# A change to a kernel

A Trainium2 kernel in raw Bass. Each change is traced through the code before it is run; then its result is given, and at the end why.

## The inputs

The reference program's inputs, by name, type and shape:

~~~text
L0_attn_x: float32 [16, 1024, 256]
L0_attn_W_omega: float32 [256, 256]
L0_attn_b_omega: float32 [256]
L0_attn_log_scale: float32 [256]
L0_attn_ln_gamma: float32 [1024]
L0_attn_ln_beta: float32 [1024]
L0_attn_W1: float32 [512, 1024]
L0_attn_b1: float32 [512]
L0_attn_W2: float32 [256, 512]
L0_attn_b2: float32 [256]
L0_ffn_W1: float32 [1024, 256]
L0_ffn_b1: float32 [1024]
L0_ffn_W2: float32 [256, 1024]
L0_ffn_b2: float32 [256]
~~~

## The kernel

This version passes the check below. Parts that the changes do not touch are left out, as marked.

~~~python
from contextlib import ExitStack
import concourse.bass as bass
from concourse import mybir
ALU = mybir.AluOpType
ACT = mybir.ActivationFunctionType
AX = mybir.AxisListType
F32 = mybir.dt.float32
F16 = mybir.dt.float16
BF16 = mybir.dt.bfloat16
U32 = mybir.dt.uint32
ABSMAX = bass.bass_isa.ReduceOp.absmax
P = 128
# ... lines 13 to 20 left out
def phase_mixer_layer(nc, x, w_omega, b_omega, log_scale, ln_gamma, ln_beta, w1, b1, w2, b2,
                      f_w1, f_b1, f_w2, f_b2, pos_table, out):
    BATCH, SEQ, D = x.shape
    E1, C = w1.shape
    F = f_w1.shape[0]
    CH = 512
    NT = CH // P
    CHUNKS = BATCH * SEQ // CH
    KD, KC, KE, KF = D // P, C // P, E1 // P, F // P
    PER_SEQ = SEQ // CH
    assert PER_SEQ == 2 and KD == 2 and C == 4 * D and KE == 4 and KF == 8
    SLOTS = 4
# ... lines 33 to 36 left out
    with ctx:
        def sb(name, shape, dt=F32):
            return ctx.enter_context(nc.sbuf_tensor(name, shape, dt))
        def sem(name):
            return ctx.enter_context(nc.semaphore(name))
# ... lines 42 to 48 left out
        wo_hi = sb("wo_hi", [P, KD, D], F16)
        wo_lo = sb("wo_lo", [P, KD, D], F16)
        w1_hi = sb("w1_hi", [P, KC, E1], F16)
        w1_lo = sb("w1_lo", [P, KC, E1], F16)
        w2_hi = sb("w2_hi", [P, KE, D], F16)
        w2_lo = sb("w2_lo", [P, KE, D], F16)
        fw1_t = sb("fw1_t", [P, KD, F], F16)
        fw2_t = sb("fw2_t", [P, KF, D], F16)
# ... lines 57 to 68 left out
        fb1 = sb("fb1", [P, KF])
        relu_bias = sb("relu_bias", [P, KF])
# ... lines 71 to 89 left out
        xs = sb("xs", [P, NT, D])
        xs2 = sb("xs2", [P, NT, D])
# ... lines 92 to 97 left out
        sq1 = sb("sq1", [P, 2, NT])
        lean1 = sb("lean1", [P, 2, NT])
        lean2 = sb("lean2", [P, NT])
        bn2 = sb("bn2", [P, NT, 6])
        mv2 = sb("mv2", [P, NT, 2])
        ve2 = sb("ve2", [P, NT])
        rs2 = sb("rs2", [P, NT])
        cmu = sb("cmu", [P, NT])
        cmu2 = sb("cmu2", [P, NT])
        csq = sb("csq", [P, NT])
        cvar = sb("cvar", [P, NT])
# ... lines 109 to 116 stand in the diff
        sn = sb("sn", [P, KD, CH])
        cs = sb("cs", [P, KD, CH])
        cmr = sb("cmr", [P, KD, CH])
        cmi = sb("cmi", [P, KD, CH])
        mr = sb("mr", [P, KD, CH])
        mi = sb("mi", [P, KD, CH])
        mr_carry = sb("mr_carry", [P, KD, 1])
        mi_carry = sb("mi_carry", [P, KD, 1])
        rr = sb("rr", [P, KD, CH])
        ri = sb("ri", [P, KD, CH])
        qa = sb("qa", [P, KD, CH])
        qb = sb("qb", [P, KD, CH])
        sqr = sb("sqr", [P, KD, CH])
        rb = sb("rb", [P, CH])
        q_hi = sqr[:, 1, 0:CH // 2].bitcast(F16)
        q_lo = sqr[:, 1, CH // 2:CH].bitcast(F16)
# ... lines 133 to 138 stand in the diff
        minus_down = rows2[:, 0, 1].bitcast(BF16).rearrange("p (i q) -> p i q", q=P)
        KB = 256
        arena = sb("arena", [P, 64 * KB])
        ch = arena[:, 0:16 * KB].bitcast(F16).rearrange("p (b k n) -> p b k n", b=2, k=KC)
        cl = arena[:, 16 * KB:32 * KB].bitcast(F16).rearrange("p (b k n) -> p b k n", b=2, k=KC)
        z = arena[:, 32 * KB:40 * KB].rearrange("p (k n) -> p k n", k=KE)
        gh = arena[:, 40 * KB:44 * KB].bitcast(F16).rearrange("p (k n) -> p k n", k=KE)
        gl = arena[:, 44 * KB:48 * KB].bitcast(F16).rearrange("p (k n) -> p k n", k=KE)
        rf = arena[:, 48 * KB:56 * KB].rearrange("p (k n) -> p k n", k=SLOTS)
        rh = arena[:, 56 * KB:60 * KB].bitcast(F16).rearrange("p (k n) -> p k n", k=SLOTS)
        rl = arena[:, 60 * KB:64 * KB].bitcast(F16).rearrange("p (k n) -> p k n", k=SLOTS)
# ... lines 150 to 157 left out
        fw1_in = arena[:, 56 * KB:64 * KB].rearrange("p (m d) -> p m d", m=KF)
        fw1_signs = x1[:, :, :, :].rearrange("p b t d -> p (b t d)").bitcast(F16)\
            .rearrange("p (s m d) -> p s m d", s=2, m=KF)
        fw2_signs = arena[:, 56 * KB:64 * KB].bitcast(F16).rearrange("p (s m f) -> p s m f", s=2, m=KD)
        w2_in = xs2[:, :, :].rearrange("p t d -> p (t d)").rearrange("p (m f) -> p m f", m=KD)
        wo_in = h2.rearrange("p k n -> p (k n)").bitcast(F32).rearrange("p (m d) -> p m d", m=KD)
        bias_cols = l2.rearrange("p k n -> p (k n)").bitcast(F32).rearrange("p (i q) -> p i q", q=P)
        ps = ctx.enter_context(nc.psum_tensor("ps", [P, 8, CH], F32))
# ... lines 166 to 208 left out
        rs1_done, xs_done, gain_done = sem("rs1_done"), sem("xs_done"), sem("gain_done")
# ... lines 210 to 212 left out
        t1_done, xf_done, xh_done, xl_done = sem("t1_done"), sem("xf_done"), sem("xh_done"), sem("xl_done")
        omega_done, u_done, y_done = sem("omega_done"), sem("u_done"), sem("y_done")
        ycarry_done, turn_done, frac_done = sem("ycarry_done"), sem("turn_done"), sem("frac_done")
        abs_done, sin_done, cos_done = sem("abs_done"), sem("sin_done"), sem("cos_done")
        cmr_done, cmi_done = sem("cmr_done"), sem("cmi_done")
        sumr_done, sumi_done = sem("sumr_done"), sem("sumi_done")
# ... lines 219 to 225 left out
        qh_done, ql_done = sem("qh_done"), sem("ql_done")
        stats_done, cmu_done, cmu2_done = sem("stats_done"), sem("cmu_done"), sem("cmu2_done")
        csq_done, cvar_done, cve_done, crs_done = sem("csq_done"), sem("cvar_done"), sem("cve_done"), sem("crs_done")
        spread_done, rbs_done = sem("spread_done"), sem("rbs_done")
        w1_done = [sem(f"w1_done{m}") for m in range(KE)]
        z_done = [sem(f"z_done{m}") for m in range(KE)]
        g_done = [sem(f"g_done{m}") for m in range(KE)]
        gh_done = [sem(f"gh_done{m}") for m in range(KE)]
        gl_done = [sem(f"gl_done{m}") for m in range(KE)]
        w2_done, x1_done = sem("w2_done"), sem("x1_done")
        bn2_done, mv2_done, ve2_done = sem("bn2_done"), sem("mv2_done"), sem("ve2_done")
# ... lines 237 to 247 stand in the diff
                self.eng, self.even, self.held = eng, even, {}
                if not isinstance(even, int):
                    for plus in range(7):
                        self.value(1, plus)
                    for plus in (0, 16, 32, 48):
                        self.value(8, plus)
            def value(self, times, plus):
                if isinstance(self.even, int):
                    return times * self.even + plus
                if (times, plus) not in self.held:
                    self.held[times, plus] = self.eng.snap(self.eng.to_reg(self.even * times + plus))
                return self.held[times, plus]
        class Step:
            def __init__(self, counts, odd):
                self.counts, self.odd = counts, odd
            def chunk(self, ahead):
                c = Chunk(self.counts, self.odd + ahead)
                return c if c.exists() else None
        class Chunk:
            def __init__(self, counts, more):
                self.counts, self.more = counts, more
                self.index = counts.even + more
                self.b = more % 2
            def exists(self):
                return not isinstance(self.index, int) or 0 <= self.index < CHUNKS
        def wait(eng, s, value):
            if not isinstance(value, int) or value > 0:
                eng.wait_ge(s, value)
        def need(eng, s, c, back=0):
            wait(eng, s, c.counts.value(1, c.more + 1 - back))
        def need_dma(eng, pair, c, back=0):
# ... lines 279 to 288 stand in the diff
            for s in range(first, CHUNKS):
                step(Step(Counts(eng, s - s % 2), s % 2))
        groups = [([(wo_in, e, k) for k in range(KD) for e in range(KD)],
                   wo_hi[:, :, :].rearrange("p k e -> p (k e)"), wo_lo[:, :, :].rearrange("p k e -> p (k e)"), 0)]
        for k in range(KC):
            groups.append(([(w1_halves[m // 2], m % 2, k) for m in range(KE)], w1_hi[:, k, :], w1_lo[:, k, :], 1))
        for k in range(0, KE, 2):
            groups.append(([(w2_in, e, k + i) for i in range(2) for e in range(KD)],
                           w2_hi[:, k:k + 2, :].rearrange("p k e -> p (k e)"),
                           w2_lo[:, k:k + 2, :].rearrange("p k e -> p (k e)"), 2))
        W1_GROUPS = range(1, 1 + KC)
# ... lines 300 to 307 left out
        for k in range(0, KF, 2):
# ... lines 309 to 314 left out
        def group_out(eng, n):
            if n == 0:
                eng.wait_ge(p_wo_lo, 1)
            elif n < BIAS_GROUP:
                eng.wait_ge(p_lo, n)
            else:
                eng.wait_ge(p_plain, n - BIAS_GROUP + 1)
        def first_chunks(eng):
            return [Chunk(Counts(eng, 0), more) for more in range(2)]
        def prepared(eng):
            eng.wait_ge(p_lo, len(W1_GROUPS))
            eng.wait_ge(p_scales, 3)
            eng.wait_ge(p_thr, 1)
            eng.wait_ge(p_tab, 16)
        block = ctx.enter_context(nc.Block())
        @block.sync
        def _(sp):
            sp.dma_start(wo_in, w_omega.rearrange("(m p) d -> p m d", p=P)).then_inc(p_wo, 16)
            sp.dma_start(x_rows[:, 0], x_v[0]).then_inc(x_loaded[0], 16)
            for vector, src in ((b1_raw, b1), (fb1, f_b1)):
                sp.dma_start(vector[:, :], src.rearrange("(m p) -> p m", p=P),
                             allow_slow_non_contiguous=True).then_inc(p_vec, 16)
            sp.dma_start(pos_rsqrt[:, :], pos_table[0].partition_broadcast(P)).then_inc(p_pos, 16)
            for i, src in enumerate((b2, f_b2)):
                sp.dma_start(bias_cols_in[:, i], src.rearrange("(m p) -> p m", p=P),
                             allow_slow_non_contiguous=True).then_inc(p_vec, 16)
            sp.dma_start(x_rows[:, 1], x_v[1]).then_inc(x_loaded[1], 16)
            sp.dma_start(fw1_in, f_w1.rearrange("(m p) d -> p m d", p=P)).then_inc(p_fw1, 16)
            sp.dma_start(fw2_in, f_w2.rearrange("(m p) f -> p m f", p=P)).then_inc(p_fw2, 16)
            sp.dma_start(pos_inv[:, :], pos_table[1].partition_broadcast(P)).then_inc(p_tab, 16)
            def step(s):
                if c := s.chunk(0):
                    need(sp, x1_done, c)
                    sp.dma_start(out_v[c.index], x1[:, c.b]).then_inc(stored[c.b], 16)
                if c := s.chunk(4):
                    need(sp, scaled_done, c, 2)
                    sp.dma_start(x_rows[:, c.b], x_v[c.index]).then_inc(x_loaded[c.b], 16)
                if c := s.chunk(0):
                    need(sp, h2_done, c)
                    need(sp, l2_done, c)
                    need_block(sp, f1_done, KF - 1, c, 1)
                    sp.sem_inc(turn2_begun, 1)
# ... lines 357 to 362 stand in the diff
                sp.wait_ge(added[i], 16 * (CHUNKS // 2))
        @block.gpsimd
        def _(pool):
            pool.memset(ident[:, :], 0.0).then_inc(p_zero, 1)
            pool.wait_ge(p_zero, 1)
            pool.affine_select(out=ident[:, :], in_=ident[:, :], compare_op=ALU.not_equal, fill=1.0, base=0,
                               pattern=[[-1, P]], channel_multiplier=1).then_inc(p_ident, 1)
            pool.memset(e_base[:, :], 2.718281828459045).then_inc(p_const, 1)
            pool.memset(minus_half[:, :], -0.5).then_inc(p_const, 1)
            pool.memset(one_half[:, :], 0.5).then_inc(p_const, 1)
            pool.wait_ge(p_const, 3)
# ... lines 374 to 376 left out
            def retrieve(c):
                need(pool, ra_done, c)
                need(pool, qa_done, c)
                pool.dma_start(rr[:, :, :], qa[:, :, :], accum_op=ALU.add).then_inc(rr_done, 16)
                need(pool, rb_done, c)
                need(pool, qb_done, c)
                pool.dma_start(ri[:, :, :], qb[:, :, :], accum_op=ALU.add).then_inc(ri_done, 16)
            def output_sum(c):
                need(pool, out_done, c)
                pool.dma_start(out_v[c.index], x1[:, c.b], accum_op=ALU.add).then_inc(added[c.b], 16)
# ... lines 387 to 393 left out
            def step(s):
                before, now, nxt, ahead, far = s.chunk(-1), s.chunk(0), s.chunk(1), s.chunk(2), s.chunk(3)
# ... lines 396 to 401 left out
                if far:
                    inverse_std_1(far)
# ... lines 404 to 409 left out
            def square_sums(c):
                need(pool, sqr_done, c)
                need(pool, sqi_done, c)
                need(pool, cl_done[3], c)
                pool.tensor_tensor(sqr[:, :, :], sqr[:, :, :], turn[:, :, :], ALU.add).then_inc(q2_done, 1)
                need(pool, q2_done, c)
                pool.tensor_tensor(sqr[:, 0], sqr[:, 0], sqr[:, 1], ALU.add).then_inc(q_done, 1)
            def square_lo(c, after):
                if after:
                    need(pool, frac_done, after)
                need(pool, q_done, c)
                need(pool, qh_done, c)
                pool.tensor_tensor(q_lo, sqr[:, 0], q_hi, ALU.subtract).then_inc(ql_done, 1)
# ... lines 423 to 428 stand in the diff
            pool.wait_ge(p_om, 32)
            pool.tensor_tensor(exp_ls[:, :], e_base[:, :], lscale[:, :], ALU.pow).then_inc(p_exp, 1)
            inverse_std_1(first)
            pool.wait_ge(p_root, 1)
            pool.tensor_tensor(mags_all[:, 1:2], mags_all[:, 1:2], one_half[:, :], ALU.pow).then_inc(p_max, 1)
            inverse_std_1(second)
            product_imag_sin(first)
            retrieve(first)
            square_sums(first)
            prepared(pool)
            run(pool, step, -1)
            output_sum(Chunk(Counts(pool, CHUNKS - 2), 1))
        @block.scalar
        def _(act):
            for vector, src in ((b_om, b_omega), (lscale, log_scale)):
                act.dma_start(vector[:, :], src.rearrange("(m p) -> p m", p=P),
                              allow_slow_non_contiguous=True).then_inc(p_om, 16)
            act.dma_start(gamma_rows, ln_gamma.partition_broadcast(P)).then_inc(p_w1, 16)
            act.dma_start(w1_in, w1.rearrange("(m p) c -> p m c", p=P)).then_inc(p_w1, 16)
            act.dma_start(beta_rows, ln_beta.partition_broadcast(P)).then_inc(p_w1, 16)
            act.dma_start(w2_in, w2.rearrange("(m p) f -> p m f", p=P)).then_inc(p_w2, 16)
            def base_scaled(c):
                need(act, gain_done, c)
                need(act, x1_done, c, 2)
                for j in range(NT):
                    last = act.activation(base[:, c.b, j], x_rows[:, c.b, j], ACT.Identity,
# ... lines 455 to 461 stand in the diff
                                          scale=rs1[:, c.b, j:j + 1], bias=lean1[:, c.b, j:j + 1])
                last.then_inc(xs_done, 1)
# ... lines 464 to 469 stand in the diff
                                          scale=rs2[:, j:j + 1], bias=lean2[:, j:j + 1])
                last.then_inc(xs2_done, 1)
            def whole_turns(c):
                need(act, y_done, c)
                need(act, q2_done, c, 1)
                act.activation(turn[:, :, :], ph[:, :, :], ACT.Identity, bias=rounder[:, 0:1]).then_inc(turn_done, 1)
            def output(c):
                need_block(act, f2_done, KF - 1, c)
                need(act, xs2_done, c)
                need_dma(act, stored, c)
# ... lines 480 to 485 left out
            def cosine(c):
# ... lines 487 to 489 left out
                act.activation(cs[:, :, :], turn[:, :, :], ACT.Sin, scale=-TWO_PI,
                               bias=half_pi[:, 0:1]).then_inc(cos_done, 1)
            def context_hi(c, part, src):
                need(act, w1_done[KE - 1], c, 2)
                act.copy(ch[:, c.b, 2 * part:2 * part + 2], src).then_inc(ch_done[part], 1)
            def modulated_hi(c):
                need(act, cmr_done, c)
                context_hi(c, 0, cmr[:, :, :])
                need(act, cmi_done, c)
# ... lines 499 to 508 left out
            def sums_hi(c):
                need(act, q_done, c)
                act.copy(q_hi, sqr[:, 0]).then_inc(qh_done, 1)
            def square_imag(c):
                need(act, mi_done, c)
                need(act, cos_done, c)
                act.activation(turn[:, :, :], mi[:, :, :], ACT.Square, scale=SQUARE_SCALE).then_inc(sqi_done, 1)
            def spread_out(c):
                need(act, spread_done, c)
                need(act, z_done[KE - 1], c, 1)
                act.copy(rb[:, :], ps[:, 2]).then_inc(rbs_done, 1)
            def gelu(c, m):
                need(act, z_done[m], c)
                act.activation(z[:, m], z[:, m], ACT.Gelu, scale=z_down[:, 0:1], bias=b1_full[:, m:m + 1])\
                   .then_inc(g_done[m], 1)
            def gelu_hi(c, m):
# ... lines 525 to 530 stand in the diff
                act.copy(rows2[:, :, 0], xs2[:, :, :]).then_inc(h2_done, 1)
            def first_turned(c):
                need(act, t1_done, c)
                need(act, cmr_done, c, 1)
                need(act, cmi_done, c, 1)
# ... lines 536 to 542 stand in the diff
                    need_block(act, rl_done, m - SLOTS, c)
# ... lines 544 to 557 stand in the diff
                    sums_hi(nxt)
                if before:
                    output(before)
                if ahead:
                    whole_turns(ahead)
                    base_scaled(ahead)
                    sine(ahead)
                if now:
                    normalise_2(now)
                if ahead:
                    cosine(ahead)
                if nxt and not now:
                    for n in W2_GROUPS:
                        group_hi(n)
                    for n in W2_GROUPS:
                        group_lo(n)
                    group_hi(BIAS_GROUP)
                if now:
                    second_hi(now)
                if ahead:
# ... lines 578 to 583 stand in the diff
                    gelu(nxt, 1)
                    gelu_hi(nxt, 0)
                    gelu(nxt, 2)
                    gelu_hi(nxt, 1)
                if now:
                    relu(now, 0)
                if nxt:
                    gelu_hi(nxt, 2)
                if nxt and not now:
                    gelu(nxt, 3)
                    gelu_hi(nxt, 3)
# ... lines 595 to 599 left out
                    relu(now, 2)
                    relu_hi(now, 1)
                    relu_hi(now, 2)
                if nxt and now:
                    gelu(nxt, 3)
                if now:
                    relu(now, 3)
                    relu_hi(now, 3)
                if nxt and now:
                    gelu_hi(nxt, 3)
                if now:
# ... lines 611 to 623 stand in the diff
                    square_imag(ahead)
                    retrieved_hi(ahead)
                if now:
                    relu_hi(now, 6)
                    relu_hi(now, 7)
                if ahead:
                    square_real(ahead)
                if far:
                    act.activation(idle_sine[:, :], half_pi[:, 0:1], ACT.Sin)
            def group_hi(n):
                tiles, hi, lo, scale = groups[n]
                act.wait_ge(p_turned, n + 1)
                if lo is None:
                    act.copy(hi, ps[:, group_banks[n], :]).then_inc(p_plain, 1)
# ... lines 638 to 658 left out
            first_turned(first)
            first_hi(first)
# ... lines 661 to 665 left out
            for m in range(KE):
                act.activation(w1_gamma[m], w1_gamma[m], ACT.Identity,
                               bias=minus_mean[:, m:m + 1]).then_inc(p_fold, 1)
# ... lines 669 to 686 left out
            first_turned(second)
            first_hi(second)
# ... lines 689 to 692 left out
            square_real(first)
            square_imag(first)
            retrieved_hi(first)
            base_scaled(first)
            act.activation(idle_sine[:, :], half_pi[:, 0:1], ACT.Sin)
            prepared(act)
            run(act, step, -1)
            output(Chunk(Counts(act, CHUNKS - 2), 1))
        @block.tensor
        def _(pe):
            pe.wait_ge(p_ident, 1)
# ... lines 704 to 718 stand in the diff
                        last = pe.matmul(ps[:, 2 + e], w[:, k, e * P:(e + 1) * P], a[:, k],
                                         start=(i == 0), stop=(i == len(passes) - 1))
                last.then_inc(omega_done, 1)
            def context_stats(c, after):
                for part in range(4):
                    need(pe, ch_done[part], c)
                    need(pe, cl_done[part], c)
                if after:
                    need(pe, u_done, after)
                for j in range(NT):
                    halves = [(a, k) for k in range(KC) for a in (ch, cl)]
# ... lines 730 to 744 left out
            def hidden(c, m):
                if m < 2:
                    need(pe, x1_done, c, 1)
                else:
                    need_block(pe, relu_done, KF - 4 + m, c, 2)
# ... lines 750 to 757 left out
                last.then_inc(w1_done[m], 1)
            def ffn_in(c, m, after):
                if m == 0:
                    need_turned(pe, c)
                    if isinstance(c.index, int) and c.index == 0:
                        pe.wait_ge(p_plain, 1 + len(SIGN_GROUPS))
                if m >= KE:
                    need_block(pe, relu_done, m - KE, c)
                elif after:
                    need(pe, z_done[m], after)
                passes = [(a, k) for k in range(KD) for a in (h2, l2)]
# ... lines 769 to 775 stand in the diff
                    for j in range(NT):
                        pe.matmul(ps_rows_a[:, j], ones_h[:, :], bias_row[:, 1], start=(j % 2 == 0), stop=False,
                                  skip_group_check=True)
                need_block(pe, rh_done, m, c)
                need_block(pe, rl_done, m, c)
                for j in range(NT):
                    for a in (rh, rl):
# ... lines 783 to 789 stand in the diff
                    need_block(pe, relu_done, KE + 1, before)
                if not before:
                    pe.wait_ge(p_lo, W2_GROUPS[-1])
                    pe.wait_ge(p_plain, 1)
                for m in range(KE):
                    need(pe, gh_done[m], c)
                    need(pe, gl_done[m], c)
                for j in range(NT):
                    pe.matmul(ps_rows_b[:, j], ones_h[:, :], bias_row[:, 0], start=True, stop=False)
                    passes = [(a, w, m) for m in range(KE) for a, w in ((gh, w2_hi), (gh, w2_lo), (gl, w2_hi))]
                    for i, (a, w, m) in enumerate(passes):
# ... lines 801 to 803 left out
            def step(s):
                now, nxt, ahead, far = s.chunk(0), s.chunk(1), s.chunk(2), s.chunk(3)
# ... lines 806 to 811 left out
                    context_stats(nxt, ahead)
                    if not now:
                        for n in W2_GROUPS:
                            less_hi(n)
                        turn_group(BIAS_GROUP)
                if nxt:
                    hidden(nxt, 2)
                    spread(nxt)
                    hidden(nxt, 3)
                for m in range(KF):
                    if now:
# ... lines 823 to 830 stand in the diff
                if nxt:
                    mixer_out(nxt, now)
                if far:
                    omega(far)
                if now:
                    for m in range(KF - LAG, KF):
                        ffn_out(now, m)
            def bank_free(n):
                used = [i for i in range(n) if group_banks[i] == group_banks[n]]
                if used:
                    group_out(pe, used[-1])
# ... lines 842 to 882 left out
            first_transposes(first)
# ... lines 884 to 891 left out
            first_transposes(second)
# ... lines 893 to 906 left out
        def _(dve):
# ... lines 908 to 916 left out
            def statistics_1(c):
# ... lines 918 to 929 left out
                dve.tensor_scalar(ve1[:, :], mv1[:, c.b, :, 1], EPS, LN_SCALE ** -2, ALU.add, ALU.mult)\
# ... lines 931 to 936 left out
            def gains_1(c):
                need(dve, rs1_done, c)
                need(dve, scaled_done, c, 2)
                need(dve, xs_done, c, 2)
                dve.scalar_tensor_tensor(out=lean1[:, c.b], in0=rs1[:, c.b], scalar=-1.0,
                                         in1=mv1[:, c.b, :, 0], op0=ALU.mult, op1=ALU.mult).then_inc(lean1_done, 1)
                dve.tensor_scalar(gain1[:, c.b], rs1[:, c.b], 1.0 / LN_SCALE, 1.0, ALU.mult, ALU.add)
                dve.scalar_tensor_tensor(out=shift1[:, c.b], in0=rs1[:, c.b], scalar=-1.0 / LN_SCALE,
                                         in1=mv1[:, c.b, :, 0], op0=ALU.mult, op1=ALU.mult).then_inc(gain_done, 1)
            def unit_squares(c):
                need(dve, rs1_done, c)
                need(dve, csq_done, c, 2)
                dve.scalar_tensor_tensor(out=sq1[:, c.b], in0=rs1[:, c.b], scalar=float(D),
                                         in1=mv1[:, c.b, :, 1], op0=ALU.mult, op1=ALU.mult).then_inc(sq1a_done, 1)
                need(dve, sq1a_done, c)
                dve.tensor_tensor(sq1[:, c.b], sq1[:, c.b], rs1[:, c.b], ALU.mult).then_inc(sq1_done, 1)
# ... lines 953 to 959 stand in the diff
                need(dve, sin_done, c, 1)
                table = pos_rsqrt[:, c.b * CH:(c.b + 1) * CH]
                for k in range(KD):
                    last = dve.scalar_tensor_tensor(out=ph[:, k], in0=ps[:, 2 + k], scalar=om_bias[:, k:k + 1],
                                                    in1=table, op0=ALU.add, op1=ALU.mult)
                last.then_inc(u_done, 1)
            def phase_sums(c):
                need(dve, u_done, c)
                if c.b:
                    need(dve, ycarry_done, c)
                for k in range(KD):
                    last = dve.tensor_tensor_scan(ph[:, k], ones[:, 0:1].to_broadcast([P, CH]), ph[:, k],
                                                  ph_carry[:, k] if c.b else 0.0, ALU.mult, ALU.add)
                last.then_inc(y_done, 1)
                if not c.b:
                    need(dve, y_done, c)
                    dve.tensor_copy(ph_carry[:, :, :], ph[:, :, CH - 1:CH]).then_inc(ycarry_done, 2)
            def fraction(c):
                need(dve, turn_done, c)
                if not c.b:
                    need(dve, ycarry_done, c, -1)
# ... lines 981 to 990 stand in the diff
            def sums_imag(c):
                need(dve, cmi_done, c)
                need(dve, sqi_done, c, 1)
                if c.b:
                    need(dve, icarry_done, c)
                for k in range(KD):
                    last = dve.tensor_tensor_scan(mi[:, k], ones[:, 0:1].to_broadcast([P, CH]), cmi[:, k],
                                                  mi_carry[:, k] if c.b else 0.0, ALU.mult, ALU.add)
                last.then_inc(sumi_done, 1)
                if not c.b:
                    need(dve, sumi_done, c)
                    dve.tensor_copy(mi_carry[:, :, :], mi[:, :, CH - 1:CH]).then_inc(icarry_done, 2)
            def sums_real(c):
                need(dve, cmr_done, c)
                if c.b:
                    need(dve, rcarry_done, c)
                for k in range(KD):
                    last = dve.tensor_tensor_scan(mr[:, k], ones[:, 0:1].to_broadcast([P, CH]), cmr[:, k],
                                                  mr_carry[:, k] if c.b else 0.0, ALU.mult, ALU.add)
                last.then_inc(sumr_done, 1)
                if not c.b:
                    need(dve, sumr_done, c)
                    dve.tensor_copy(mr_carry[:, :, :], mr[:, :, CH - 1:CH]).then_inc(rcarry_done, 2)
            def memory_real(c):
                need(dve, sumr_done, c)
                if not c.b:
                    need(dve, rcarry_done, c, -1)
                table = pos_inv[:, c.b * CH:(c.b + 1) * CH].unsqueeze(1).to_broadcast([P, KD, CH])
                dve.tensor_tensor(mr[:, :, :], mr[:, :, :], table, ALU.mult).then_inc(mr_done, 1)
            def memory_imag(c):
# ... lines 1021 to 1023 left out
                table = pos_inv[:, c.b * CH:(c.b + 1) * CH].unsqueeze(1).to_broadcast([P, KD, CH])
# ... lines 1025 to 1039 left out
            def context_lo(c, part, src):
                need(dve, ch_done[part], c)
                need(dve, w1_done[KE - 1], c, 2)
                dve.tensor_tensor(cl[:, c.b, 2 * part:2 * part + 2], src, ch[:, c.b, 2 * part:2 * part + 2],
                                  ALU.subtract).then_inc(cl_done[part], 1)
            def context_variance(c):
# ... lines 1046 to 1048 left out
                dve.scalar_tensor_tensor(out=csq[:, :], in0=ps[:, 3, NT:2 * NT], scalar=SQUARE_SCALE ** -2,
                                         in1=sq1[:, c.b], op0=ALU.mult, op1=ALU.add).then_inc(csq_done, 1)
# ... lines 1051 to 1053 left out
                need(dve, csq_done, c)
                dve.scalar_tensor_tensor(out=cvar[:, :], in0=csq[:, :], scalar=RSTD_SCALE ** -2 / C, in1=cmu2[:, :],
                                         op0=ALU.mult, op1=ALU.subtract).then_inc(cvar_done, 1)
                need(dve, cvar_done, c)
                need(dve, crs_done, c, 1)
                dve.tensor_scalar(cve[:, :], cvar[:, :], 0.0, EPS * (LN_SCALE / RSTD_SCALE) ** 2, ALU.max, ALU.add)\
                   .then_inc(cve_done, 1)
            def scale_hidden(c, m):
                need(dve, w1_done[m], c)
                need(dve, rbs_done, c)
                need(dve, gl_done[m], c, 1)
                dve.tensor_tensor(z[:, m], ps[:, 4 + m], rb[:, :], ALU.mult).then_inc(z_done[m], 1)
            def gelu_lo(c, m):
                need(dve, gh_done[m], c)
                need(dve, w2_done, c, 1)
                dve.scalar_tensor_tensor(out=gl[:, m], in0=z[:, m], scalar=up[:, 3:4], in1=gh[:, m],
                                         op0=ALU.mult, op1=ALU.subtract).then_inc(gl_done[m], 1)
            def mixer_residual(c):
# ... lines 1072 to 1074 left out
                dve.scalar_tensor_tensor(out=x1[:, c.b], in0=ps_rows_b, scalar=h_down[:, 0:1], in1=base[:, c.b],
                                         op0=ALU.mult, op1=ALU.add).then_inc(x1_done, 1)
# ... lines 1077 to 1087 left out
            def spread_2(c):
                need(dve, mv2_done, c)
                need(dve, rs2_done, c, 1)
                dve.tensor_scalar(ve2[:, :], mv2[:, :, 1], EPS, LN_SCALE ** -2, ALU.add, ALU.mult)\
                   .then_inc(ve2_done, 1)
            def second_lo(c):
                need(dve, h2_done, c)
                need_turned(dve, c, 1)
                dve.tensor_tensor(rows2[:, :, 1], xs2[:, :, :], rows2[:, :, 0], ALU.subtract).then_inc(l2_done, 1)
            def relu_lo(c, m):
                need_block(dve, rh_done, m, c)
                if m >= SLOTS:
                    need_block(dve, f2_done, m - SLOTS, c)
# ... lines 1101 to 1107 stand in the diff
                    lean_2(now)
                if ahead:
                    fraction(ahead)
                if far:
                    statistics_1(far)
                if nxt and not now:
                    bias_pieces()
                    dve.wait_ge(p_fw1, 16)
                    signs(0, fw1_in, fw1_signs)
                if ahead:
                    modulate_imag(ahead)
# ... lines 1119 to 1121 left out
                if far:
                    gains_1(far)
                if nxt:
                    context_variance(nxt)
                if far:
                    unit_squares(far)
                if now:
                    second_lo(now)
                if ahead:
                    sums_real(ahead)
                if nxt:
# ... lines 1133 to 1138 stand in the diff
                    retrieve_real_cos(ahead)
                if nxt:
                    scale_hidden(nxt, 3)
                if nxt and not now:
                    dve.wait_ge(p_fw2, 16)
                    dve.wait_ge(p_tern, 2)
                    signs(1, fw2_in, fw2_signs)
                    for m in range(KE):
                        gelu_lo(nxt, m)
                if now:
                    relu_lo(now, 0)
# ... lines 1150 to 1157 left out
                    context_lo(ahead, 0, cmr[:, :, :])
                if nxt and now:
                    gelu_lo(nxt, 1)
                if now:
                    relu_lo(now, 3)
                if nxt and now:
                    gelu_lo(nxt, 2)
                if now:
                    relu_lo(now, 4)
                if nxt and now:
                    gelu_lo(nxt, 3)
# ... lines 1169 to 1175 stand in the diff
                    context_lo(ahead, 3, ri[:, :, :])
                if now:
                    relu_lo(now, 6)
                    relu_lo(now, 7)
                if nxt and not now:
                    dve.wait_ge(p_turned, FW1_TURNED)
                if nxt:
                    mixer_residual(nxt)
                if far:
                    phase_turns(far)
                if nxt:
                    statistics_2(nxt)
                    spread_2(nxt)
                if far:
                    phase_sums(far)
# ... lines 1191 to 1197 left out
            def bias_pieces():
# ... lines 1199 to 1202 left out
                for n in range(3):
                    link(dve.tensor_copy(bias_piece[:, :, :], bias_cols_in[:, :, :]))
                    last = dve.tensor_copy(cols[:, :, :, n], bias_piece[:, :, :])
                    if n < 2:
                        link(last)
                        link(dve.tensor_tensor(bias_cols_in[:, :, :], bias_cols_in[:, :, :], bias_piece[:, :, :],
                                               ALU.subtract))
# ... lines 1210 to 1234 left out
            dve.scalar_tensor_tensor(out=groups[0][2], in0=ps[:, group_banks[0], :], scalar=up[:, 0:1],
                                     in1=groups[0][1], op0=ALU.mult, op1=ALU.subtract).then_inc(p_wo_lo, 1)
            unit_squares(first)
            def gamma_mult(m):
                dve.tensor_tensor_reduce(w1_gamma[m], w1_in[:, m], gamma_rows, 1.0, 0.0, ALU.mult, ALU.add,
                                         row_mean[:, m:m + 1]).then_inc(p_gamma, 1)
            def beta_dot(m):
                dve.tensor_tensor_reduce(w_tmp, w1_in[:, m], beta_rows, 1.0, 0.0, ALU.mult, ALU.add,
# ... lines 1243 to 1247 left out
            first_lo(first)
# ... lines 1249 to 1268 left out
            link(dve.tensor_tensor(b1_full[:, :], b1_dot[:, :], b1_raw[:, :], ALU.add))
# ... lines 1270 to 1288 left out
            first_lo(second)
            dve.wait_ge(p_spread, 3)
            link(dve.tensor_reduce(pw[:, 2:5], ps[:, 7, 0:3 * P].rearrange("p (i q) -> p i q", q=P), AX.X, ALU.max))
            link(dve.scalar_tensor_tensor(out=pw[:, 3:4], in0=mags_all[:, 1:2], scalar=C ** 0.5,
                                          in1=pw[:, 3:4], op0=ALU.mult, op1=ALU.add))
            link(dve.tensor_scalar(pw[:, 4:5], pw[:, 4:5], float(D), None, ALU.add))
# ... lines 1295 to 1299 left out
            dve.tensor_scalar(relu_bias[:, :], fb1[:, :], up[:, 4:5], None, ALU.mult)
            dve.tensor_tensor(h_up[:, :], up[:, 2:3], up[:, 3:4], ALU.mult).then_inc(p_scales, 1)
            dve.wait_ge(p_mean, 1)
            link(dve.tensor_scalar(thr[:, :], ps[:, 7, 3 * P:3 * P + 2], 1.0 / (F * D), EPS, ALU.mult, ALU.add))
# ... lines 1304 to 1334 left out
~~~

## The check

Each version is built for the chip and then run in the instruction-level simulator with its race detector on. The run must end, and the outputs must be finite and agree with the reference within bounds. A version can fail by a data race, a semaphore race, a deadlock, NaN or inf, wrong values, a read of memory that it has not written, or a refusal by the build. The simulator fills memory that was never written with NaN and refuses most reads of bytes that still belong to an earlier tile.

## Change 1, to the kernel above

~~~diff
--- before.py
+++ after.py
@@ -109,8 +109,8 @@
         cve = sb("cve", [P, NT])
         crs = sb("crs", [P, NT])
         xf = sb("xf", [P, KD, CH])
-        xh = sb("xh", [P, KD, CH], F16)
-        xl = sb("xl", [P, KD, CH], F16)
+        turned1 = sb("turned1", [P, 2, KD, CH], F16)
+        xh, xl = turned1[:, 0], turned1[:, 1]
         ph = sb("ph", [P, KD, CH])
         ph_carry = sb("ph_carry", [P, KD, 1])
         turn = sb("turn", [P, KD, CH])
@@ -133,6 +133,7 @@
         ones_h = sb("ones_h", [P, P], F16)
         turned2 = sb("turned2", [P, 2, KD, CH], F16)
         h2, l2 = turned2[:, 0], turned2[:, 1]
+        rows1 = xs2[:, :, :].bitcast(F16).rearrange("p t (i d) -> p t i d", i=2)
         rows2 = sb("rows2", [P, NT, 2, D], F16)
         ident_h = rows2[:, 0, 0, 0:P]
         minus_ident_h = rows2[:, 0, 0, P:2 * P]
@@ -237,11 +238,13 @@
         rs2_done, xs2_done = sem("rs2_done"), sem("xs2_done")
         h2_done, l2_done = sem("h2_done"), sem("l2_done")
         turn2_begun, turned2_done = sem("turn2_begun"), sem("turned2_done")
-        f1_done = [sem(f"f1_done{m}") for m in range(SLOTS)]
-        relu_done = [sem(f"relu_done{m}") for m in range(SLOTS)]
-        rh_done = [sem(f"rh_done{m}") for m in range(SLOTS)]
-        rl_done = [sem(f"rl_done{m}") for m in range(SLOTS)]
-        f2_done = [sem(f"f2_done{m}") for m in range(SLOTS)]
+        h1_done, l1_done = sem("h1_done"), sem("l1_done")
+        turn1_begun, turned1_done = sem("turn1_begun"), sem("turned1_done")
+        f1_done = sem("f1_done")
+        relu_done = sem("relu_done")
+        rh_done = sem("rh_done")
+        rl_done = sem("rl_done")
+        f2_done = sem("f2_done")
         out_done = sem("out_done")
         class Counts:
             def __init__(self, eng, even):
@@ -279,10 +282,12 @@
             wait(eng, pair[c.b], c.counts.value(8, 8 * (c.more - c.b - back) + 16))
         def need_sum(eng, s, c, back=0):
             wait(eng, s, c.counts.value(16, 16 * (c.more + 1 - back)))
+        def need_turned1(eng, c, back=0):
+            wait(eng, turned1_done, 16 * NT * (min(c.index, CHUNKS - 1) - 1 - back))
         def need_turned(eng, c, back=0):
             wait(eng, turned2_done, c.counts.value(16 * NT, 16 * NT * (c.more + 1 - back)))
-        def need_block(eng, sems, m, c, back=0):
-            wait(eng, sems[m % SLOTS], c.counts.value(2, 2 * (c.more - back) + m // SLOTS + 1))
+        def need_block(eng, s, m, c, back=0):
+            wait(eng, s, c.counts.value(KF, KF * (c.more - back) + m + 1))
         def stand_alone(eng):
             eng.wait_ge(p_ones, 1)
         def run(eng, step, first):
@@ -357,6 +362,14 @@
                     for j in range(NT):
                         sp.dma_start(turned2[:, :, :, j * P:(j + 1) * P].rearrange("p i k n -> p (i k) n"),
                                      rows2[:, j].rearrange("p i d -> p (i d)"), transpose=True).then_inc(turned2_done, 16)
+                if c := s.chunk(3):
+                    need(sp, l1_done, c, 2)
+                    need(sp, xf_done, c, 1)
+                    need(sp, omega_done, c, 1)
+                    sp.sem_inc(turn1_begun, 1)
+                    for j in range(NT):
+                        sp.dma_start(turned1[:, :, :, j * P:(j + 1) * P].rearrange("p i k n -> p (i k) n"),
+                                     rows1[:, j].rearrange("p i d -> p (i d)"), transpose=True).then_inc(turned1_done, 16)
             run(sp, step, -2)
             for i in range(2):
                 sp.wait_ge(stored[i], 16 * (CHUNKS // 2))
@@ -423,6 +436,7 @@
             def product_imag_sin(c):
                 need(pool, mi_done, c)
                 need(pool, sin_done, c)
+                need(pool, sumr_done, c)
                 need_sum(pool, rr_done, c, 1)
                 pool.tensor_tensor(qa[:, :, :], mi[:, :, :], sn[:, :, :], ALU.mult).then_inc(qa_done, 1)
             first, second = first_chunks(pool)
@@ -455,7 +469,7 @@
                                           scale=gain1[:, c.b, j:j + 1], bias=shift1[:, c.b, j:j + 1])
                 last.then_inc(scaled_done, 1)
             def normalise_1(c):
-                need(act, t1_done, c, 1)
+                need(act, t1_done, c, 1) if c.index < 3 else need(act, l1_done, c, 3)
                 need(act, lean1_done, c)
                 for j in range(NT):
                     last = act.activation(xs[:, j], x_rows[:, c.b, j], ACT.Identity,
@@ -464,6 +478,7 @@
             def normalise_2(c):
                 need(act, h2_done, c, 1)
                 need(act, l2_done, c, 1)
+                need_turned1(act, c, -2) if c.index + 2 < CHUNKS else need_turned1(act, c, -1)
                 need(act, lean2_done, c)
                 for j in range(NT):
                     last = act.activation(xs2[:, j], x1[:, c.b, j], ACT.Identity,
@@ -525,6 +540,10 @@
                 need(act, g_done[m], c)
                 need(act, w2_done, c, 1)
                 act.activation(gh[:, m], z[:, m], ACT.Copy, scale=up[:, 3:4]).then_inc(gh_done[m], 1)
+            def first_rows_hi(c):
+                need(act, xs_done, c)
+                need(act, l2_done, c, 3)
+                act.copy(rows1[:, :, 0], xs[:, :, :]).then_inc(h1_done, 1)
             def second_hi(c):
                 need(act, xs2_done, c)
                 need_turned(act, c, 1)
@@ -536,7 +555,7 @@
                 act.copy(xf[:, :, :], ps[:, 2:4]).then_inc(xf_done, 1)
             def first_hi(c):
                 need(act, xf_done, c)
-                act.copy(xh[:, :, :], xf[:, :, :]).then_inc(xh_done, 1)
+                act.copy(xh, xf[:, :, :]).then_inc(xh_done, 1)
             def relu(c, m):
                 need_block(act, f1_done, m, c)
                 if m >= SLOTS:
@@ -544,14 +563,14 @@
                 else:
                     need_block(act, rl_done, m + SLOTS, c, 1)
                 act.activation(rf[:, m % SLOTS], ps[:, 4 + m % KE], ACT.Relu, scale=relu_scale[:, 0:1],
-                               bias=relu_bias[:, m:m + 1]).then_inc(relu_done[m % SLOTS], 1)
+                               bias=relu_bias[:, m:m + 1]).then_inc(relu_done, 1)
             def relu_hi(c, m):
                 need_block(act, relu_done, m, c)
                 if m >= SLOTS:
                     need_block(act, f2_done, m - SLOTS, c)
                 else:
                     need_block(act, f2_done, m + SLOTS, c, 1)
-                act.copy(rh[:, m % SLOTS], rf[:, m % SLOTS]).then_inc(rh_done[m % SLOTS], 1)
+                act.copy(rh[:, m % SLOTS], rf[:, m % SLOTS]).then_inc(rh_done, 1)
             def step(s):
                 before, now, nxt, ahead, far = s.chunk(-1), s.chunk(0), s.chunk(1), s.chunk(2), s.chunk(3)
                 if nxt:
@@ -578,6 +597,7 @@
                     modulated_hi(ahead)
                 if far:
                     normalise_1(far)
+                    first_rows_hi(far)
                 if nxt:
                     spread_out(nxt)
                     gelu(nxt, 0)
@@ -611,13 +631,9 @@
                     relu(now, 4)
                     relu(now, 5)
                     relu_hi(now, 4)
-                if far:
-                    first_turned(far)
                 if now:
                     relu_hi(now, 5)
                     relu(now, 6)
-                if far:
-                    first_hi(far)
                 if now:
                     relu(now, 7)
                 if ahead:
@@ -704,15 +720,18 @@
             pe.wait_ge(p_ones, 1)
             def first_transposes(c):
                 need(pe, xs_done, c)
-                need(pe, rbs_done, c, 2)
-                need(pe, csq_done, c, 2)
                 for k in range(KD):
                     for j in range(NT):
                         last = pe.transpose(ps[:, 2 + k, j * P:(j + 1) * P], xs[:, j, k * P:(k + 1) * P], ident[:, :])
                 last.then_inc(t1_done, 1)
             def omega(c):
-                need(pe, xh_done, c)
-                need(pe, xl_done, c)
+                if c.index < 2:
+                    need(pe, xh_done, c)
+                    need(pe, xl_done, c)
+                else:
+                    need_turned1(pe, c)
+                    need(pe, rbs_done, c, 2)
+                    need(pe, csq_done, c, 2)
                 for e in range(KD):
                     passes = [(w, a, k) for w, a in ((wo_hi, xh), (wo_hi, xl), (wo_lo, xh)) for k in range(KD)]
                     for i, (w, a, k) in enumerate(passes):
@@ -769,7 +788,7 @@
                 for i, (a, k) in enumerate(passes):
                     last = pe.matmul(ps[:, 4 + m % KE], fw1_t[:, k, m * P:(m + 1) * P], a[:, k],
                                      start=(i == 0), stop=(i == len(passes) - 1))
-                last.then_inc(f1_done[m % SLOTS], 1)
+                last.then_inc(f1_done, 1)
             def ffn_out(c, m):
                 if m == 0:
                     need(pe, out_done, c, 1)
@@ -783,7 +802,7 @@
                         last = pe.matmul(ps_rows_a[:, j], a[:, m % SLOTS, j * P:(j + 1) * P], fw2_t[:, m],
                                          start=False, stop=(m == KF - 1 and a is rl),
                                          skip_group_check=True)
-                last.then_inc(f2_done[m % SLOTS], 1)
+                last.then_inc(f2_done, 1)
             def mixer_out(c, before):
                 if before:
                     need_block(pe, relu_done, KE, before)
@@ -823,8 +842,6 @@
                         ffn_in(now, m, nxt)
                         if m >= LAG:
                             ffn_out(now, m - LAG)
-                    if m == 1 and far:
-                        first_transposes(far)
                 if nxt and not now:
                     for n in SIGN_GROUPS:
                         turn_signs(n)
@@ -953,7 +970,15 @@
             def first_lo(c):
                 need(dve, xh_done, c)
                 need(dve, omega_done, c, 1)
-                dve.tensor_tensor(xl[:, :, :], xf[:, :, :], xh[:, :, :], ALU.subtract).then_inc(xl_done, 1)
+                dve.tensor_tensor(xl, xf[:, :, :], xh, ALU.subtract).then_inc(xl_done, 1)
+            def first_rows_lo(c):
+                need(dve, h1_done, c, 2)
+                dve.tensor_tensor(rows1[:, :, 1], xs[:, :, :], rows1[:, :, 0], ALU.subtract).then_inc(l1_done, 1)
+            def first_join(c):
+                need_turned1(dve, c)
+                need(dve, cmr_done, c, 1)
+                need(dve, cmi_done, c, 1)
+                dve.tensor_tensor(xf[:, :, :], xh, xl, ALU.add).then_inc(xf_done, 1)
             def phase_turns(c):
                 need(dve, omega_done, c)
                 need(dve, abs_done, c, 1)
@@ -981,10 +1006,12 @@
                 dve.scalar_tensor_tensor(out=ph[:, :, :], in0=turn[:, :, :], scalar=ROUND, in1=ph[:, :, :],
                                          op0=ALU.subtract, op1=ALU.subtract).then_inc(frac_done, 1)
             def modulate_real(c):
+                need(dve, xf_done, c)
                 need(dve, cos_done, c)
                 need(dve, ch_done[0], c, 1)
                 dve.tensor_tensor(cmr[:, :, :], xf[:, :, :], cs[:, :, :], ALU.mult).then_inc(cmr_done, 1)
             def modulate_imag(c):
+                need(dve, xf_done, c)
                 need(dve, sin_done, c)
                 need(dve, ch_done[1], c, 1)
                 dve.tensor_tensor(cmi[:, :, :], xf[:, :, :], sn[:, :, :], ALU.mult).then_inc(cmi_done, 1)
@@ -1101,7 +1128,7 @@
                 else:
                     need_block(dve, f2_done, m + SLOTS, c, 1)
                 dve.tensor_tensor(rl[:, m % SLOTS], rf[:, m % SLOTS], rh[:, m % SLOTS], ALU.subtract)\
-                   .then_inc(rl_done[m % SLOTS], 1)
+                   .then_inc(rl_done, 1)
             def step(s):
                 now, nxt, ahead, far = s.chunk(0), s.chunk(1), s.chunk(2), s.chunk(3)
                 if now:
@@ -1133,6 +1160,8 @@
                     scale_hidden(nxt, 0)
                     scale_hidden(nxt, 1)
                     scale_hidden(nxt, 2)
+                if far:
+                    first_rows_lo(far)
                 if ahead:
                     memory_real(ahead)
                     retrieve_imag_cos(ahead)
@@ -1169,7 +1198,7 @@
                 if now:
                     relu_lo(now, 5)
                 if far:
-                    first_lo(far)
+                    first_join(far)
                 if ahead:
                     context_lo(ahead, 1, cmi[:, :, :])
                     context_lo(ahead, 2, rr[:, :, :])
~~~

### Trace

1. The diff, in order.
- `xh`, `xl` become the two halves of `turned1` [P,2,KD,CH] F16.
- `rows1` is an F16 view of `xs2`, with two halves per row.
- The slot semaphore lists `f1/relu/rh/rl/f2_done` become single semaphores; `h1_done`, `l1_done`, `turn1_begun`, `turned1_done` are new.
- `need_turned1` is added; `need_block` counts KF per chunk.
- SP's step gains `if c := s.chunk(3)` with four transposes from `rows1` to `turned1`.
- Pool's `product_imag_sin` also waits on `sumr_done`.
- ACT: waits of `normalise_1` and `normalise_2` change, `first_rows_hi` is added, and `first_turned(far)` and `first_hi(far)` leave the step.
- PE: `first_transposes(far)` leaves the step and `omega` splits at index 2.
- DVE: `first_rows_lo` and `first_join` are added, `first_lo(far)` leaves the step, and the modulates wait on `xf_done`.

2. Views. `xs2` is [P,4,256] F32, so its F16 view is [P,4,512], and `rows1[:, j, i]` has 256 elements. Together `rows1[:, j]` is 512 F16 wide, the same as `rows2[:, j]`, and the destination slice of `turned1` has the form of `turned2`'s. The transpose is 2-byte, writes SBUF, and is issued from SP; the Trainium skill requires SP or ACT for the plain transpose. Both transposing users are on SP, so there is one transpose stream. `turned1` takes the bytes of the old `xh` plus `xl`, so space does not grow.

3. Single counters. Does `need_block` at KF*index + m + 1 name the right increment? The code posts each of the five from one engine; the printed ACT and DVE calls of `relu`, `relu_hi` and `relu_lo` run upward in m, with lines 595 to 599 and 1150 to 1157 left out. ACT and DVE queues are strict FIFO, and matmuls complete in program order. For chunk 1, m=2 the value is 11, the third increment of that chunk. A wait with back=1 and m+4 is the same event as before. The merge holds as far as printed.

4. `run` is printed whole: `for s in range(first, CHUNKS): step(Step(Counts(eng, s - s % 2), s % 2))`. Every index is a Python int, so `c.index < 3` and `min(c.index, CHUNKS - 1)` are build-time tests. No register enters them.

5. Counts on ACT and DVE. They start at s=-1, where `far` is chunk 2. So `h1_done` and `l1_done` reach i-1 after chunk i. `first_rows_lo` waits `need(dve, h1_done, c, 2)`, for chunk 2 the value 2+1-2=1. `normalise_1` of chunk 3 waits l1_done at 3+1-3=1, that is chunk 2's low half, so `xs` is free. `first_rows_hi` of chunk 2 waits l2_done at 0, and of chunk 3 at 1, which is chunk 0's `second_lo` reading `xs2`. These close.

6. `need_turned1` for chunk 2 waits 16*4*(2-1)=64. It therefore assumes that the first batch of transposes ever issued is chunk 2's. Does SP begin there? SP calls `run(sp, step, -2)`, one step earlier than the other engines, because it also loads `chunk(4)`.
At s=-2, Python gives s % 2 = 0, so even=-2 and odd=0. `s.chunk(3)` has more=3 and index=-2+3=1. `exists()` tests 0 <= 1 < CHUNKS, which is true. Nothing in `if c := s.chunk(3)` excludes chunk 1.

7. What SP does in that step. The `chunk(4)` part waits scaled_done at 1. For chunk 1, `need(sp, l1_done, c, 2)` is -2+3+1-2=0, which `wait` skips. `xf_done` and `omega_done` are waited at 1, chunk 0's values. Then four transposes read `rows1`, where `xs2` is still `w2_in`, and write all of `turned1`. No `first_rows_hi` or `first_rows_lo` exists for chunk 1.

8. Who else uses `turned1` then? Chunk 1 goes through `first_hi(second)`, `first_lo(second)` and an `omega` on PE with index 1, which reads `xh` and `xl` after `xl_done` reaches 2. ACT's `first_hi(second)` precedes `base_scaled(first)` in ACT's program, so `scaled_done` orders that write before the DMA. The PE read is not covered: SP waited for `omega_done` only at 1. PE's prologue lines are left out, so a hidden chain cannot be wholly excluded, but ACT waits on `y_done` of chunk 1 only in its step, after `scaled_done` 1. The suspicion stands and needs a stronger witness.

9. The witness is chunk 2. The four stray transposes raise `turned1_done` to 64. At s=-1 SP issues chunk 2's transposes after l1_done 1, xf_done 2 and omega_done 2; these raise it from 64 to 128. DVE's `first_join(2)` and PE's `omega(2)` wait only 64, which the stray batch supplies. So `first_join` reads `xh`, `xl` while chunk 2's DMA writes the same bytes, and no line orders them. Likewise `normalise_2` of chunk 0 waits 64*(0-1+2)=64 before overwriting `xs2`, when the DMA reading chunk 2's rows needs 128. The lag of one batch repeats for each chunk.

10. Could increments also mix? SP does not wait for the stray batch before issuing chunk 2's, and the Trainium skill says that DMAs in flight on one semaphore can fill each other's counts. A wait at 64 could be met by a mixture, a secondary semaphore ambiguity.

11. The last trip, checked for a hang. `normalise_2` of chunk CHUNKS-1 uses back=-1, giving 64*(CHUNKS-1). With chunk 1 counted, batches 1 to CHUNKS-1 total exactly 64*(CHUNKS-1), so this wait ends. Without the stray batch it would be short by 64.

12. Remaining places. `omega` for index 2 onward carries the `rbs_done` and `csq_done` waits that `first_transposes` lost, so banks 2 and 3 are guarded. In the ACT step `first_rows_hi` stands ahead of `spread_out`, and DVE's `first_rows_lo` stands behind `scale_hidden`; neither waits on the other backwards. `first_join` keeps the modulate waits before rewriting `xf`.

13. Weighing. The stray batch at s=-2 is certain on every schedule. It leaves the DMA write of `turned1` unordered with the readers of chunk 2, and probably already with chunk 1's `omega`. A semaphore race is the nearest rival. The forecast is that a data race on `turned1` is reported first.

Verdict before the run: it fails with a data race (chance of passing: 4 in 100).

### Result

The version failed with a data race.

~~~text
RaceCondition: Single-core race (core 0)
WRITE(turned1) without proper synchronization with prior op READ(turned1) which is DVE instruction #98, but this WRITE is only synchronized with DVE instructions through #96. The current op is SDMA packets on HWDGE queue of SP (qSPDynamicHW) engines 0,1,2,3,4,5,6,7,8,9,10,11,12,13,14,15 (#12 on engine 0).
Prior Instruction I-19125 : DVE TensorTensor wait:S[omega_done]>=1 out=[dt.float16@turned1_set+1024:[[2048, 128], [1, 1024]]] in=[dt.float32@xf_set:[[1024, 128], [1, 1024]], dt.float16@turned1_set:[[2048, 128], [1, 1024]]] op=AluOpType.subtract  update:S[xl_done]++1
Current Instruction I-68 :  SP DmaTransposeAnt out=[dt.float16@turned1_set:[[2048, 128], [512, 4], [1, 128]]] in=[dt.float16@xs2_set:[[2048, 128], [1, 512]]] tile_src_rows=16 tile_src_cols=128  update:S[turned1_done]+=16
~~~

## Trying a fix

Steps 6 to 8 found it: SP's `s.chunk(3)` at s=-2 is chunk 1. The prior read is chunk 1's `first_lo` (`omega_done>=1`, DVE #98); the DMA is ordered only through #96. Start at chunk 2, and clamp `index - back`, because step 11's last wait otherwise lacks 64.

~~~diff
--- before.py
+++ after.py
@@ -284,5 +284,5 @@
             wait(eng, s, c.counts.value(16, 16 * (c.more + 1 - back)))
         def need_turned1(eng, c, back=0):
-            wait(eng, turned1_done, 16 * NT * (min(c.index, CHUNKS - 1) - 1 - back))
+            wait(eng, turned1_done, 16 * NT * (min(c.index - back, CHUNKS - 1) - 1))
         def need_turned(eng, c, back=0):
             wait(eng, turned2_done, c.counts.value(16 * NT, 16 * NT * (c.more + 1 - back)))
@@ -363,5 +363,5 @@
                         sp.dma_start(turned2[:, :, :, j * P:(j + 1) * P].rearrange("p i k n -> p (i k) n"),
                                      rows2[:, j].rearrange("p i d -> p (i d)"), transpose=True).then_inc(turned2_done, 16)
-                if c := s.chunk(3):
+                if (c := s.chunk(3)) and c.index >= 2:
                     need(sp, l1_done, c, 2)
                     need(sp, xf_done, c, 1)
~~~

Chunk 2's batch now raises `turned1_done` from 0 to 64, the value its readers wait for. The last two calls of `normalise_2` wait for 64*(CHUNKS-2), exactly the batches issued, so the end does not hang. The next batch waits for `omega_done` and `xf_done`, so batches cannot mix. The remaining risk is an ordering in left-out lines that the removed PE and ACT waits used to supply; it seems modest. Chance of passing: 84 in 100.

The patched version passed the check.

The run passes, so the stray batch and the count of the last waits are settled together; neither hunk was tested alone, and the patched version was not run on a chip. The patch cures the fault: chunk 1 no longer starts a transpose, and `need_turned1` now stops at the batches issued. It adds no wait and gives up no part of the change. The printed code shows no other place to mend.

## Why change 1 failed

The rule comes from the message: a DMA write needs synchronization with a compute instruction's earlier read of the same bytes. Before the change `xh` and `xl` were written by ACT and DVE alone: `first_lo` waited for `xh_done`, and `omega` for `xh_done` and `xl_done`. The stray DMA overwrites the bytes that both read, and it waits for `scaled_done`, `xf_done` and `omega_done` at 1, not for `xl_done` 2, which `first_lo(second)` posts, or for `omega_done` 2.

A chip could be harmed (not run): SP's waits do not hold the DMA behind `first_lo(second)`, and the extra 64 lets `first_join(2)` pass before chunk 2's data lands.

The trace in hindsight. Steps 6 and 7 decided it: index 1 at s=-2, with waits 0, 1 and 1. Step 8 listed `first_lo(second)` but argued only from PE's read; the message names the DVE read, and settles that nothing unseen orders the DMA behind that read. Step 8's PE race is not named by the message, but it follows from that finding: chunk 1's `omega` waits for `xl_done` 2, which `first_lo(second)` posts after its read, so the DMA is not ordered behind that `omega` either.

Step 9's lag recounts correctly: 64 met by the stray batch, 128 needed. The failing run stopped before it could show steps 9 to 11. The patched version has neither the lag nor step 10's mixing: for i of 2 or more, batch i+1 waits for `xf_done` of chunk i, which `first_join` posts only after 64*(i-1). Its clamp also prevents step 11's shortfall.

To carry over. When an instruction is added to a step function whose engine starts its run earlier than the others, evaluate its chunk index in the first trip, check that a producer exists for that chunk and that its write is ordered behind the earlier reads of the same bytes, and recount every wait on its semaphore from the first increment really issued.
